# A change to a kernel

A Trainium2 kernel in raw Bass. Each change is traced through the code before it is run; then its result is given, and at the end why.

## The inputs

From the reference program:

~~~python
kernel_name = 'mk_adaln_d1_jaxref_r8_2bd802'
~~~

The reference program's inputs, by name, type and shape:

~~~text
L0_attn_x: float32 [8, 512, 128]
L0_attn_Wqkv: float32 [384, 128]
L0_attn_bqkv: float32 [384]
L0_attn_Wout: float32 [128, 128]
L0_attn_bout: float32 [128]
L0_attn_gamma: float32 [128]
L0_attn_beta: float32 [128]
L0_ffn_ln1_w: float32 [128]
L0_ffn_ln1_b: float32 [128]
L0_ffn_w_qkv: float32 [128, 384]
L0_ffn_w_proj: float32 [128, 128]
L0_ffn_ln2_w: float32 [128]
L0_ffn_ln2_b: float32 [128]
L0_ffn_gate_w: float32 [128, 8]
L0_ffn_gate_b: float32 [8]
L0_ffn_w1: float32 [8, 128, 512]
L0_ffn_w2: float32 [8, 512, 128]
L0_c: float32 [8, 128]
L0_wmod: float32 [128, 768]
~~~

## The kernel

This version passes the check below. Parts that the changes do not touch are left out, as marked.

~~~python
import concourse.bass as bass
from concourse import mybir
from contextlib import ExitStack
import math
F32 = mybir.dt.float32
BF16 = mybir.dt.bfloat16
I32 = mybir.dt.int32
U32 = mybir.dt.uint32
ALU = mybir.AluOpType
ACT = mybir.ActivationFunctionType
AX = mybir.AxisListType.X
P = 128
B = 8
L = 512
D = 128
H = 16
E = D // H
C = L // P
T = B * C
NE = 8
HID = 4 * D
HC = HID // P
MT = T + NE - 1
G = 4
GH = H // G
VW = 32
S = H // 2
KR = 6 * E
HALF = P // 2
# ... lines 30 to 32 left out
HS = D + NE
LAG = 2
Q_PART = (0, 0, 0, 1, 1, 2)
K_PART = (0, 1, 2, 0, 1, 0)
LIN_HALF = [(p // GH) % 2 for p in range(H)]
# ... lines 38 to 48 left out
C_LEFT = C_FIRST + NE
# ... lines 50 to 53 left out
def adaln_kernel(nc, x, wqkv, bqkv, wout, bout, gamma, beta, ln1_w, ln1_b, w_qkv, w_proj,
# ... lines 55 to 62 left out
    with top:
        def sb(name, shape, dt=F32, ctx=top):
            return ctx.enter_context(nc.sbuf_tensor(name, shape, dt))
        k.bank = [top.enter_context(nc.psum_tensor(f"bank{i}", [P, 4 * P], F32)) for i in range(4)]
# ... lines 67 to 71 left out
        k.h_all = sb("h_all", [P, (T + LAG) * HS])
        k.h_tiles = k.h_all[:].rearrange("p (t s) -> p t s", s=HS)
        k.qs = [sb(f"q_stack{i}", [P, S, L], BF16) for i in range(2)]
        k.ks = [sb(f"k_stack{i}", [P, S, L], BF16) for i in range(2)]
# ... lines 76 to 81 left out
        k.w1_all, k.w2_all = arena[:, 0:NE * HID], arena[:, NE * HID:2 * NE * HID]
# ... lines 83 to 86 left out
        k.ident = k.cst[:, C_ID:C_ID + P]
# ... lines 88 to 95 left out
        k.gatew = sb("gatew", [P, NE])
# ... lines 97 to 100 left out
        k.rows = sb("rows", [P, 2 * D])
        k.BV, k.BO = k.rows[:, 0:D], k.rows[:, D:2 * D]
        k.gateb = sb("gateb", [P, NE])
# ... lines 104 to 106 left out
        def tiles(ap, n):
            return ap.rearrange("p (c d) -> p c d", c=n)
# ... lines 109 to 114 left out
        k.tiles, k.rep = tiles, rep
# ... lines 116 to 124 left out
def small_loads(nc, sp, k, sem):
    def row(ap, n):
        return ap.rearrange("(o d) -> o d", o=1).to_broadcast([P, n])
    loads = [
        (k.BO, row(k.bout, D)),
        (k.gatew[:], k.gate_w),
        (k.gateb[:], row(k.gate_b, NE)),
# ... lines 132 to 149 left out
def wait(eng, sem, value):
    if isinstance(value, int) and value <= 0:
        return
    eng.wait_ge(sem, value)
def store_parts(sp, dst, parts, stored):
    sp.dma_start(dst.rearrange("z p l -> p z l"), parts[:]).then_inc(stored, 16)
STACK_LOADS = [(side, half, i) for i in range(3) for side in range(2) for half in range(2)]
N_STACK = len(STACK_LOADS) * 16
def load_stack(eng, k, dram, u, b, side, half, i, loaded):
    n, first = 3 - i, HALF * half + E * (0, 3, 5)[i]
    dst = (k.ks if side else k.qs)[u][first:first + E * n].rearrange("p s l -> p (s l)")
    src = dram[b].rearrange("(z i) (h e s) l -> z h e i s l", z=2, h=2, e=E)[side, half].rearrange(
# ... lines 162 to 177 left out
def attention(nc, k):
    with ExitStack() as ctx, ExitStack() as early:
# ... lines 180 to 183 left out
        qs, ks, vp, ones = k.qs, k.ks, k.vp, k.ones
# ... lines 185 to 213 left out
        d_den, d_on, d_ot = d([C, H]), d([C, D]), d([C, 2 * D])
        gatew, shift = d([NE]), d([P])
        half, cen, sq, gy = d([D]), d([D]), d([D]), d([D])
        nm, ve, rs = d([1]), d([1]), d([1])
        st4, mv4 = d([C, 6]), d([C, 2])
        ve4, nm4, rs4, nb4 = d([C]), d([C]), d([C]), d([C])
        rows_out = k.tiles(k.a_space[:, 5504 - 3 * D * C:], C)
        h = k.h_tiles
        d_nt = k.fq_all[:].rearrange("p (u g q) -> p u g q", u=2, g=G)
        pt = k.places.rearrange("p (r x h f) -> p r x h f", r=2, x=2, h=2)
# ... lines 224 to 269 left out
            return a[:, b * W + c * D:b * W + (c + 1) * D]
        def h_of(b):
            return k.h_tiles[:, b * C:(b + 1) * C, 0:D]
        def row(vector, b):
            return k.rep(k.mod4[:, vector + b * D:vector + (b + 1) * D], C)
        def feature(b, z):
            return k.fq_all[:, b * L:(b + 1) * L] if z == 0 else a_fk[:]
        STEPS = range(-3, B + 1)
        d_s_vp = sem("d_values")
        d_s_m, d_s_mr, d_s_mt, d_s_mc = sem("d_max_scores"), sem("d_maxima"), sem("d_maxima_turned"), sem("d_maxima_copied")
        d_s_row = [sem(f"d_maxima_rows{i}") for i in range(2)]
        d_s_s, d_s_e, d_s_pv, d_s_ne = sem("d_scores"), sem("d_probs"), sem("d_values_summed"), sem("d_numerators_out")
        d_s_ft, d_s_fr, d_s_fo = sem("d_turned"), sem("d_reciprocals"), sem("d_normalised")
        d_s_fb, d_s_fe, d_s_fp, d_s_fh = sem("d_turned_back"), sem("d_output_copied"), sem("d_projected"), sem("d_y_ready")
        d_s_gw, d_s_gp, d_s_gb = sem("d_gate_weights"), sem("d_gate_shift_product"), sem("d_gate_bias")
        d_s_pl, d_s_xn, d_s_xy = sem("d_pool_step"), sem("d_last_normed"), sem("d_rows_ready")
        d_s_st, d_s_mv, d_s_ve = sem("d_end_stats"), sem("d_end_means"), sem("d_end_variances")
        d_s_nm, d_s_rt, d_s_nb = sem("d_end_means_turned"), sem("d_end_rstd"), sem("d_end_shift")
# ... lines 288 to 305 stand in the diff
        def weights_in(eng, z):
            with nc.allow_non_contiguous_dma("columns of biases"):
                for half in range(2):
                    rows_of = k.wqkv[z * D:(z + 1) * D, :].rearrange("(s h e) d -> h e s d", h=2, e=E)
                    bias_of = k.bqkv[z * D:(z + 1) * D].rearrange("(s h e o) -> h e s o", h=2, e=E, o=1)
                    eng.dma_start(wl_raw[64 * half:64 * half + 64, z, :], rows_of[half]).then_inc(w_s_l, 16)
                    eng.dma_start(k.bq2[64 * half:64 * half + 64, z:z + 1], bias_of[half]).then_inc(w_s_l, 16)
        with nc.Block() as block:
            @block.sync
            def _(sp):
                def rows(n):
                    sp.wait_ge(d_s_mc, n + 1)
                    u, g = (n // G) % 2, n % G
                    for half in range(2):
                        r = HALF * half + KR
                        sp.dma_start(qs[u][r:r + 1, 2 * g:2 * g + 2, :], mt[8 * half:8 * half + 8, n % 2, :]
                                     ).then_inc(d_s_row[n % 2], 16)
                def store(f):
                    sp.wait_ge(d_s_xy, f + 1)
                    if f >= END:
                        sp.wait_ge(d_s_xl, f - END + 1)
                    else:
                        sp.wait_ge(d_s_xn, f + 1)
                    sp.dma_start(k.rows_dram[f * P:(f + 1) * P, :], rows_out[:, f % C]).then_inc(k.s_rs[f % C], 16)
# ... lines 330 to 342 left out
                def x_in(first, n, loaded):
                    sp.dma_start(k.tiles(k.x_all[:], T)[:, first * C:(first + n) * C, :],
# ... lines 345 to 363 left out
                for s in STEPS:
                    a, b = s + 1, s - 3
                    if has(a):
# ... lines 367 to 375 left out
                        if a == 0:
# ... lines 377 to 379 left out
                            for u in range(2):
                                for half in range(2):
                                    r = HALF * half + KR
                                    sp.dma_start(ks[u][r:r + 1, :, :], ones[:]).then_inc(w_s_o, 16)
# ... lines 384 to 390 left out
                    if s == B:
                        rows(0)
                    if has(b):
                        softmax_parts_out(b)
                for n in range(NB):
                    b, g = n // G, n % G
                    if n + 1 < NB:
                        rows(n + 1)
# ... lines 399 to 402 left out
                    if G < n < 2 * G - 1:
                        for e in range(NE // 2):
                            weights((n - G - 1) * NE // 2 + e)
# ... lines 406 to 409 left out
                    if n >= G + LAG:
                        store(n - G - LAG)
                for f in range(END - LAG, T):
# ... lines 413 to 416 left out
            def _(pool):
# ... lines 418 to 436 left out
                def x_shifted(b):
                    x = k.tiles(of(k.x_all, b), C)
                    pool.tensor_tensor(x, x, row(k.B_OF, b), ALU.add).then_inc(c_s_z, 1)
                def x_ready(b):
                    x, t = of(k.x_all, b), k.tiles(c_t[:], C)
# ... lines 442 to 445 left out
                    pool.tensor_tensor(x, x, c_t[:], ALU.add).then_inc(c_s_x, 1)
                def h_ready(b):
                    t = k.tiles(c_t[:], C)
# ... lines 449 to 451 left out
                    pool.tensor_tensor(h_of(b), t, row(k.SB_OF, b), ALU.add).then_inc(c_s_h, 1)
# ... lines 453 to 484 left out
                def total(src):
                    w = D // 2
                    while w:
                        done(pool.tensor_tensor(half[:, 0:w], src[:, 0:w], src[:, w:2 * w], ALU.add))
                        after()
                        src, w = half, w // 2
                def row_rest(f):
                    row, gb = rows_out[:, f % C], k.gb_all[:, f // C * D:(f // C + 1) * D]
# ... lines 493 to 495 left out
                    pool.tensor_tensor(row[:, 2 * D:3 * D], k.x_all[:, f * D:(f + 1) * D], gy[:], ALU.add
                                       ).then_inc(d_s_xy, 1)
                def rows_of(f):
                    y = h[:, f, 0:D]
                    pool.wait_ge(d_s_fh, f + 1)
                    wait(pool, d_s_xn, f)
                    wait(pool, d_s_xy, f)
                    total(y)
                    done(pool.tensor_scalar(nm[:], half[:, 0:1], -1.0 / D, None, ALU.mult))
                    after()
                    done(pool.tensor_scalar(cen[:], y, nm[:], None, ALU.add))
# ... lines 507 to 510 left out
                    done(pool.tensor_scalar(ve[:], half[:, 0:1], 1.0 / D, LN_EPS, ALU.mult, ALU.add))
# ... lines 512 to 514 left out
                    wait(pool, d_s_fb, f - C + LAG + 1 if f >= C else 0)
                    wait(pool, k.s_rs[f % C], 16 * (f // C))
                    pool.tensor_scalar(rows_out[:, f % C, 0:D], cen[:], rs[:], None, ALU.mult).then_inc(d_s_xn, 1)
# ... lines 518 to 555 left out
                done(pool.tensor_scalar(gatew[:], k.gatew[:], k.lnw[:, 2:3], None, ALU.mult))
# ... lines 557 to 567 left out
                for n in range(G, NB):
# ... lines 569 to 572 left out
                rows_of(END - 1)
                pool.wait_ge(d_s_ve, 1)
                pool.tensor_scalar(nm4[:], mv4[:, :, 0], -1.0, None, ALU.mult).then_inc(d_s_nm, 1)
# ... lines 576 to 579 left out
                for f in range(END, T):
# ... lines 581 to 584 left out
            def _(pe):
                def products(g):
# ... lines 587 to 591 left out
                    for j in range(GH):
                        for gg in range(2):
                            p = GH * (2 * hp + gg) + j
                            rows = slice(HALF * LIN_HALF[p], HALF * LIN_HALF[p] + KR)
                            last = pe.matmul(b_at[gg][:, j * P:(j + 1) * P],
                                             ks[u][rows, LIN_SLOT[p], c * P:(c + 1) * P],
                                             qs[u][rows, LIN_SLOT[p], c * P:(c + 1) * P], start=True, stop=True)
# ... lines 599 to 624 left out
                def turn(q):
                    pe.wait_ge(s_nt, q + 1)
                    wait(pe, s_on, q)
                    for g in range(G):
                        last = pe.transpose(b_tr[:, g * P:(g + 1) * P], nt[:, q % 2, g * P:(g + 1) * P], k.ident)
                    last.then_inc(s_tr, 1)
                def turn_back(q):
                    pe.wait_ge(s_on, q + 1)
                    wait(pe, s_yc, q)
                    pe.transpose(b_oy[:, 0:P], on[:, q % 2, :], k.ident).then_inc(s_ot, 1)
# ... lines 635 to 646 left out
                def a_turn(a):
                    pe.wait_ge(a_s_xn, a + 1)
                    wait(pe, c_s_r1, 2 * (a - 5) + 1)
                    for c in range(C):
                        last = pe.transpose(b_x[:, c * P:(c + 1) * P], a_xn[:, c * D:(c + 1) * D], k.ident)
# ... lines 652 to 672 left out
                def a_key_turn(a):
                    pe.wait_ge(a_s_ph, 2 * a + 2)
                    for c in range(C):
                        last = pe.transpose(b_y[:, c * P:(c + 1) * P], a_fk[:, c * P:(c + 1) * P], k.ident)
                    last.then_inc(a_s_kt, 1)
                def c_turn(b):
# ... lines 679 to 682 left out
                    for c in range(C):
                        last = pe.transpose(b_x[:, c * P:(c + 1) * P], c_xn[:, c * D:(c + 1) * D], k.ident)
# ... lines 685 to 702 left out
                def max_scores(m, x, bank):
                    b, g = m // G, m % G
                    if g == 0 and x == 0:
                        pe.wait_ge(k.s_stk[b % 2], (B // 2 + b // 2 + 1) * N_STACK)
                    qt, half, slot = x // 4, x % 2, 2 * g + x // 2 % 2
                    rows = half_rows(half, 0)
                    pe.matmul(bank[:], qs[b % 2][rows, slot, qt * P:(qt + 1) * P], ks[b % 2][rows, slot, :],
                              start=True, stop=True).then_inc(d_s_m, 1)
                def turn_maxima(m, bank):
                    pe.wait_ge(d_s_mr, m * 16 + 16)
                    pe.transpose(bank[0:4 * C, 0:P], mx[:, m % 2, :], k.ident).then_inc(d_s_mt, 1)
                def scores(n, kt, i):
                    u, g, x, half = (n // G) % 2, n % G, i // 2, 1 - i % 2
                    if n == 0 and kt == 0:
                        if i == 0:
                            pe.wait_ge(c_s_ht, LATE[0] + 1)
                        elif i == 1:
                            pe.wait_ge(c_s_vc, LATE[0])
                        elif i == 2:
                            pe.wait_ge(c_s_r1, 2 * LATE[0])
# ... lines 723 to 731 stand in the diff
                    pe.wait_ge(d_s_e, n * 16 + 4 * kt + 4)
                    if kt == 0:
                        wait(pe, d_s_ne, n)
                        if g == 0:
                            pe.wait_ge(d_s_vp, (b + 1) * C)
                    for q in range(GH):
                        last = pe.matmul(b_num[VW * q:VW * q + E + 1, :], vp[b % 2][:, kt, GH * g + q, :],
                                         pt[:, kt % 2, q % 2, q // 2, :],
                                         start=(kt == 0), stop=(kt == C - 1), tile_position=(0, VW * q),
                                         skip_group_check=True)
                    last.then_inc(d_s_pv, 1)
                def d_turn(f, bank):
                    u, c = (f // G) % 2, f % G
                    pe.wait_ge(d_s_ne, f // G * G + G)
                    for g in range(G):
                        last = pe.transpose(bank[:, g * P:(g + 1) * P], d_nt[:, u, g, c * P:(c + 1) * P], k.ident)
                    last.then_inc(d_s_ft, 1)
                def d_turn_back(f, bank):
                    pe.wait_ge(d_s_fo, f + 1)
                    last = pe.transpose(bank[:, 0:P], d_on[:, f % C, :], k.ident)
                    if gated(f):
                        pe.wait_ge(d_s_xn, f - LAG + 1)
                        last = pe.transpose(bank[:, P:2 * P], rows_out[:, (f - LAG) % C, 0:D], k.ident)
                    last.then_inc(d_s_fb, 1)
                def d_project(f, bank):
                    pe.wait_ge(d_s_fe, f + 1)
                    last = pe.matmul(bank[:, 0:P], d_ot[:, f % C, 0:D], k.wproj[:], start=True, stop=True)
                    if gated(f):
                        last = pe.matmul(bank[:, P:P + NE], d_ot[:, f % C, D:2 * D], gatew[:], start=True, stop=True)
                    last.then_inc(d_s_fp, 1)
                def gate_shift(bank):
                    pe.wait_ge(d_s_gw, 1)
                    pe.matmul(bank[:, 0:NE], shift[:], k.gatew[:], start=True, stop=True).then_inc(d_s_gp, 1)
                def early_maximum(m):
                    if m == 0:
                        pe.wait_ge(s_am, 2 * B * NL)
                    elif m == 18:
                        pe.wait_ge(s_on, B * C)
                    elif m == 19:
                        pe.wait_ge(s_yc, B * C)
                    wait(pe, d_s_mr, m - 1 if m < 18 else m - 3 if m > 19 else 0)
                    max_scores(m // 16, m % 16, early_bank(m))
                def late_turn(b, bank):
                    pe.wait_ge(c_s_n[2], b + 1)
                    for c in range(C):
                        last = pe.transpose(bank[:, c * P:(c + 1) * P], c_xn[:, c * D:(c + 1) * D], k.ident)
# ... lines 778 to 788 left out
                def bank_of_late_piece(n, kt):
                    if n == 0 and kt == 0:
                        pe.wait_ge(d_s_mr, 2 * 16)
                    elif n == 0:
                        pe.wait_ge(c_s_p1, 2 * LATE[0] + kt - 1)
                    elif n == 1 and kt == 0:
                        pe.wait_ge(c_s_vc, LATE[0] + 1)
                    elif n == 1 and kt == 2:
                        pe.wait_ge(d_s_gb, 1)
                    elif n == 2 and kt == 2:
                        pe.wait_ge(c_s_ht, LATE[1] + 1)
                    elif n == 2 and kt == 3:
                        pe.wait_ge(c_s_p1, 2 * LATE[1] + 1)
                    elif n == 3 and kt == 0:
                        pe.wait_ge(c_s_p1, 2 * LATE[1] + 2)
                    elif n == 3 and kt == 2:
                        pe.wait_ge(c_s_vc, LATE[1] + 1)
                def maximum(n, kt, j):
                    m = (n + 2) * 16 + 4 * kt + j
                    if j < 3:
                        pe.wait_ge(d_s_mr, m - 2)
                    elif n < G and kt != 1:
                        bank_of_late_piece(n, kt)
                    elif kt == 1:
                        pe.wait_ge(d_s_mc, n + 2)
                    elif kt == 2 and n >= G:
                        pe.wait_ge(d_s_fo, n - G + 1)
                    elif kt == 3 and n >= G:
                        pe.wait_ge(d_s_fe, n - G + 1)
                    elif kt == 0 and n > G:
                        pe.wait_ge(d_s_fh, n - G)
# ... lines 820 to 832 stand in the diff
                    elif n:
# ... lines 834 to 840 stand in the diff
                        turn_maxima(n + 1, bank)
                    elif n == 0 and kt == 1:
                        late_query(LATE[0], bank)
                    elif n == 0 and kt == 2:
                        late_key(LATE[0], bank)
                    elif n == 0 and kt == 3:
                        late_value(LATE[0], bank)
                    elif n == 1 and kt == 1:
                        gate_shift(bank)
                    elif n == 2 and kt == 1:
                        late_turn(LATE[1], bank)
                    elif n == 2 and kt == 2:
                        late_query(LATE[1], bank)
                    elif n == 2 and kt == 3:
                        late_key(LATE[1], bank)
                    elif n == 3 and kt == 1:
                        late_value(LATE[1], bank)
                    elif kt == 1 and n >= G:
                        d_turn(n - G, bank)
                    elif kt == 2 and n >= G:
                        d_turn_back(n - G, bank)
                    elif kt == 3 and n >= G:
                        d_project(n - G, bank)
                pe.wait_ge(w_s_v, SILU)
                pe.wait_ge(w_s_k, 32)
                pe.transpose(k.bank[1][:, 0:B], c_silu, k.ident[0:B, 0:B]).then_inc(w_s_t, 1)
                pe.wait_ge(w_s_l, 16 * 8)
                for z in range(2):
                    pe.transpose(k.bank[0][:, z * P:(z + 1) * P], wl_raw[:, z, :], k.ident).then_inc(w_s_t, 1)
                pe.wait_ge(w_s_v, CT)
                for j in range(2):
                    last = pe.matmul(k.bank[2][:, j * B:(j + 1) * B], wm[:, j * D:(j + 1) * D], ct,
                                     start=True, stop=True)
                last.then_inc(w_s_m, 1)
                for s in STEPS:
                    for d in range(NL):
                        g = s * NL + d
                        if s == -2 and d == 2:
                            pe.wait_ge(w_s_b, 16 * 5)
                            pe.transpose(k.bank[4][:, 0:P], wl_raw[:, 2, :], k.ident).then_inc(w_s_t, 1)
                        if s == -2 and d == 5:
                            pe.matmul(k.bank[3][0:B, :], ct, wm[:, 2 * D:NM * D], start=True, stop=True
                                      ).then_inc(w_s_m, 1)
                        if s == -1 and d == 5:
                            pe.wait_ge(w_s_v, WO)
                            pe.transpose(k.bank[0][:, 3 * P:4 * P], wo_pos, k.ident).then_inc(w_s_t, 1)
# ... lines 887 to 922 left out
                        if unit(g + 1):
                            products(g + 1)
                        if unit(g):
                            numerators(g)
                        if s == B:
                            for m in range(4 * d, 4 * d + 4):
                                early_maximum(m)
                            if d == 4:
                                pe.wait_ge(s_nt, B * C)
                                turn_maxima(0, b_num)
                for n in range(NB):
                    for kt in range(C):
                        step(n, kt)
                values(NB - 1, C - 1)
                for f in range(NB - G, NB):
                    wait(pe, d_s_fh, NB - G)
                    d_turn(f, ring[f % C])
                for f in range(NB - G, NB):
# ... lines 941 to 954 stand in the diff
                def masked(g):
                    dve.wait_ge(s_at, g + 1)
                    wait(dve, s_nm, g - 1)
                    for gg in range(2):
                        dve.tensor_tensor(b_am[:, g % 2, gg], k.tiles(b_at[gg][:], GH), k.rep(k.causal, GH),
                                          ALU.mult).then_inc(s_am, 1)
                def state_masked(b):
                    dve.wait_ge(s_sm, b + 1)
                    w = H * (E + 1)
                    for c in range(C - 1):
                        last = dve.tensor_tensor(spad[b % 2][:, c, :].rearrange("p (h w) -> p h w", h=H)[:, :, 0:E + 1],
                                                 b_z[:, c * w:(c + 1) * w].rearrange("p (h w) -> p h w", h=H),
                                                 k.hmask.unsqueeze(2).to_broadcast([P, H, E + 1]), ALU.mult)
                    last.then_inc(s_sp, 1)
                def normalise(q):
                    dve.wait_ge(s_tr, q + 1)
                    heads = b_tr[:].rearrange("p (h w) -> p h w", h=H)
                    dve.reciprocal(den[:, q % 2, :], heads[:, :, E]).then_inc(s_rc, 1)
# ... lines 973 to 976 left out
                def output(q):
# ... lines 978 to 980 left out
                    dve.tensor_tensor(tile(k.v_all, q // C, q % C), b_oy[:, 0:P], k.BO, ALU.add).then_inc(s_yc, 1)
                def stats(src, b, st, mv, ve, s_st, s_mv, s_ve, s_nb):
                    for c in range(C):
                        dve.bn_stats(st[:, c, :], tile(src, b, c)).then_inc(s_st, 1)
# ... lines 985 to 987 left out
                    for c in range(C):
                        dve.bn_aggr(mv[:, c, :], st[:, c, :]).then_inc(s_mv, 1)
                    dve.wait_ge(s_mv, C * (b + 1))
                    dve.tensor_scalar(ve, mv[:, :, 1], LN_EPS, None, ALU.add).then_inc(s_ve, 1)
# ... lines 992 to 997 left out
                def silu():
                    dve.wait_ge(w_s_e, 1)
                    done(dve.tensor_scalar(c_exp, c_exp, 1.0, None, ALU.add))
# ... lines 1001 to 1008 left out
                def positions(dst, src, half):
                    done(dve.tensor_copy(
                        dst.rearrange("p (a h f) -> p a h f", a=2, h=2)[:, :, half, :].rearrange("p a (j e) -> p a j e", e=E),
                        src.rearrange("p (a j h e) -> p a j h e", a=2, h=2, e=E)[:, :, :, half, :]))
                def projection_weights():
# ... lines 1014 to 1017 left out
                    done(dve.tensor_scalar(k.ca1t[:], k.bank[2][:, B:2 * B], 1.0, None, ALU.add))
                    assert step[0] == QUERY
                    dve.wait_ge(w_s_l, 16 * 8)
                    done(dve.tensor_scalar(k.bq2[:, 2:4], k.bq2[:, 0:2], FEAT_EPS, None, ALU.add))
                    dve.wait_ge(w_s_k, 32)
                    done(dve.reduce_sum(k.den_row[:], k.ident[:, E::VW], AX))
# ... lines 1024 to 1028 left out
                    for half in range(2):
                        positions(k.BV, bv_raw, half)
# ... lines 1031 to 1033 left out
                def modulations():
# ... lines 1035 to 1040 left out
                    for half in range(2):
                        positions(wo_pos, wo_raw, half)
                    after()
                    done(dve.tensor_scalar(sgn, sgn, -1.0, None, ALU.add))
# ... lines 1045 to 1054 left out
                    for z in range(2):
                        for half in range(2):
                            done(dve.tensor_copy(
                                k.wsm[:, z * D + 64 * half:z * D + 64 * half + 64].rearrange("p (e s) -> p s e", e=E),
                                ws_raw[:, z * D:(z + 1) * D].rearrange("p (s h e) -> p s h e", h=2, e=E)[:, :, half, :]))
                    for half in range(2):
                        done(dve.tensor_copy(
                            k.wsm[:, 2 * D:3 * D].rearrange("p (g h j e) -> p g h j e", g=G, h=2, e=E)[:, :, half],
                            ws_raw[:, 2 * D:3 * D].rearrange("p (g j h e) -> p g j h e", g=G, h=2, e=E)[:, :, :, half, :]))
# ... lines 1064 to 1071 left out
                def c_stats(b, m):
                    if m == 0:
                        dve.wait_ge(s_yc, C * (b + 1))
                    elif m == 1:
# ... lines 1076 to 1080 left out
                def a_relu(a, z):
                    dve.wait_ge(a_s_ex, 2 * a + z + 1)
                    dve.tensor_scalar(feature(a, z), (b_x, b_y)[z][:], k.bq2[:, 2 + z:3 + z], FEAT_EPS,
                                      ALU.add, ALU.max).then_inc(a_s_rl, 1)
                def a_feature(a, z):
                    dve.wait_ge(a_s_rl, 2 * a + z + 1)
                    dve.scalar_tensor_tensor(feature(a, z), a_ex[:, z, :], 1.0, feature(a, z), ALU.min, ALU.add
# ... lines 1088 to 1092 left out
                def a_values(a):
                    dve.wait_ge(a_s_v, a + 1)
                    dve.tensor_tensor(k.tiles(of(k.v_all, a), C), k.tiles(b_z[:], C), k.rep(k.BV, C), ALU.add
# ... lines 1096 to 1101 left out
                def maximum(m, x, bank):
                    qt, jj, half = x // 4, x // 2 % 2, x % 2
                    col = half * 8 + jj * 4 + qt
                    dve.wait_ge(d_s_m, m * 16 + x + 1)
                    dve.reduce_max(mx[:, m % 2, col:col + 1], bank[:], AX).then_inc(d_s_mr, 1)
# ... lines 1107 to 1113 left out
                def add(f, bank):
                    dve.wait_ge(d_s_fp, f + 1)
                    y = h[:, f, 0:HS if gated(f) else D]
                    dve.tensor_tensor(y, y, bank[:, 0:HS if gated(f) else D], ALU.add).then_inc(d_s_fh, 1)
# ... lines 1118 to 1120 left out
                def gate_bias(bank):
                    dve.wait_ge(d_s_gp, 1)
                    dve.tensor_tensor(h[:, LAG:T + LAG, D:HS], k.rep(bank[:, 0:NE], T), k.rep(k.gateb[:], T), ALU.add
# ... lines 1124 to 1175 left out
                            a_rest(s + 2, 1)
                        if s == B:
                            for m in range(4 * d, 4 * d + 4):
                                maximum(m // 16, m % 16, early_bank(m))
                for n in range(NB):
                    for kt in range(C):
                        if n + 2 < NB:
                            for j in range(4):
                                maximum(n + 2, 4 * kt + j, ring_bank(n, kt, j))
                                if j == 1:
                                    late_piece(n, kt)
                        if n < 2 and kt == 1:
                            c_stats(LATE[1], n + 1)
                        if kt == 3 and n == G:
                            dve.wait_ge(d_s_gb, 1)
                        if kt == 1 and n >= G:
                            d_normalise(n - G, ring_bank(n, kt, 4))
                        if kt == 3 and n >= G:
# ... lines 1194 to 1212 stand in the diff
                    act.wait_ge(s_nm, 2 * q + 2)
                    wait(act, s_tr, q - 1)
                    act.activation(nt[:, q % 2, :], b_nm[:], ACT.Identity, bias=k.den_eps[:]).then_inc(s_nt, 1)
                def output_out(q):
                    act.wait_ge(s_ot, q + 1)
                    act.activation(ot[:, q % 2, :], b_oy[:, 0:P], ACT.Copy).then_inc(s_oc, 1)
                def values(b):
                    act.wait_ge(a_s_vc, b + 1)
                    if b == 0:
                        act.wait_ge(w_s_f, 3)
                    wait(act, s_nm, NL * (b - 1))
                    act.activation(vp[b % 2][:, :, :, 0:E], of(k.v_all, b).rearrange("p (c h e) -> p c h e", c=C, h=H),
                                   ACT.Copy).then_inc(s_vp, 1)
                def a_normed(a):
                    act.wait_ge(a_s_nb, a + 1)
                    wait(act, a_s_tr, a)
                    for c in range(C):
                        last = act.activation(a_xn[:, c * D:(c + 1) * D], tile(k.x_all, a, c), ACT.Identity,
                                              bias=a_nb[:, c:c + 1], scale=a_rs[:, c:c + 1])
                    last.then_inc(a_s_xn, 1)
                def a_h_out(a):
# ... lines 1234 to 1236 left out
                    act.activation(a_ht[:], b_x[:], ACT.Identity, bias=k.sat[:, a:a + 1], scale=k.ca1t[:, a:a + 1]
                                   ).then_inc(a_s_ht, 1)
                def a_exp(a, z):
                    act.wait_ge(a_s_pj, 2 * a + z + 1)
                    act.activation(a_ex[:, z, :], (b_x, b_y)[z][:], ACT.Exp, bias=k.bq2[:, z:z + 1]).then_inc(a_s_ex, 1)
                def a_first_part(a, z):
                    act.wait_ge(a_s_ph, 2 * a + z + 1)
                    wait(act, a_s_ps, 16 * a)
                    act.activation(a_parts[:, 3 * z, :], feature(a, z), ACT.Copy).then_inc(a_s_p1, 1)
                def a_second_part(a, z):
                    act.wait_ge(a_s_r1, 2 * a + z + 1)
                    act.activation(a_parts[:, 3 * z + 1, :], a_r1[:, z, :], ACT.Copy).then_inc(a_s_p2, 1)
                def a_key_out(a):
                    act.wait_ge(a_s_kt, a + 1)
                    act.activation(h_of(a), k.tiles(b_y[:], C), ACT.Copy).then_inc(a_s_kc, 1)
                def c_normed(b, m):
# ... lines 1253 to 1255 left out
                    elif m == 2:
                        wait(act, c_s_tr, b)
                    for c in range(C):
                        last = act.activation((c_xn if m == 2 else c_t)[:, c * D:(c + 1) * D],
                                              tile((k.v_all, k.x_all, k.h_all)[m], b, c), ACT.Identity,
                                              bias=c_nb[:, m, c:c + 1], scale=c_rs[:, m, c:c + 1])
                    last.then_inc(c_s_n[m], 1)
                def c_h_out(b):
                    if b == 0:
                        act.wait_ge(w_s_sm, N_SMALL)
                    act.wait_ge(c_s_tr, b + 1)
                    act.activation(c_ht[:], b_x[:], ACT.Identity, bias=k.lnw[:, 1:2], scale=k.lnw[:, 0:1]
                                   ).then_inc(c_s_ht, 1)
                def c_first_part(b, z):
                    act.wait_ge(c_s_pj, 2 * b + z + 1)
                    wait(act, c_s_ps, 16 * b)
                    act.activation(c_parts[:, 3 * z, :], (b_x, b_z)[z][:], ACT.Copy).then_inc(c_s_p1, 1)
                def c_second_part(b, z):
                    act.wait_ge(c_s_r1, 2 * b + z + 1)
                    act.activation(c_parts[:, 3 * z + 1, :], c_r1[:, z, :], ACT.Copy).then_inc(c_s_p2, 1)
                def c_values_out(b):
                    act.wait_ge(c_s_v, b + 1)
                    act.activation(of(k.v_all, b), b_y[:], ACT.Copy).then_inc(c_s_vc, 1)
                def probs(n, kt, i):
                    x, half = i // 2, 1 - i % 2
                    s = n * 16 + kt * 4 + i
# ... lines 1282 to 1288 stand in the diff
                    act.activation(mt[:, m % 2, :], bank[0:4 * C, 0:P], ACT.Copy, scale=-1.0).then_inc(d_s_mc, 1)
                def d_output_out(f, bank):
                    act.wait_ge(d_s_fb, f + 1)
                    n = 2 * D if gated(f) else D
                    act.activation(d_ot[:, f % C, 0:n], bank[:, 0:n], ACT.Copy).then_inc(d_s_fe, 1)
                def d_numerators_out(n):
                    act.wait_ge(d_s_pv, n * C + C)
                    act.activation(d_nt[:, (n // G) % 2, n % G, :], b_num[:], ACT.Copy).then_inc(d_s_ne, 1)
                def late_out(b, z, bank):
                    act.wait_ge(c_s_pj, 2 * b + z + 1)
                    act.activation(late_f[:, 2 * (b - LATE[0]) + z, :], bank[:], ACT.Copy).then_inc(c_s_p1, 1)
                def late_values_out(b, bank):
                    act.wait_ge(c_s_v, b + 1)
                    act.activation(of(k.v_all, b), bank[:], ACT.Copy).then_inc(c_s_vc, 1)
                def late_h_out(b, bank):
                    act.wait_ge(c_s_tr, b + 1)
                    act.activation(c_ht[:], bank[:], ACT.Identity, bias=k.lnw[:, 1:2], scale=k.lnw[:, 0:1]
                                   ).then_inc(c_s_ht, 1)
                def late_piece(n, kt, i):
                    if i == 1 and n == 0 and kt == 2:
                        late_out(LATE[0], 0, ring_bank(0, 1, 4))
                    elif i == 1 and n == 0 and kt == 3:
                        late_out(LATE[0], 1, ring_bank(0, 2, 4))
                    elif i == 1 and n == 1 and kt == 0:
                        late_values_out(LATE[0], ring_bank(0, 3, 4))
                    elif i == 1 and n == 2 and kt == 2:
                        late_h_out(LATE[1], ring_bank(2, 1, 4))
                    elif i == 1 and n == 2 and kt == 3:
                        late_out(LATE[1], 0, ring_bank(2, 2, 4))
                    elif i == 1 and n == 3 and kt == 0:
                        late_out(LATE[1], 1, ring_bank(2, 3, 4))
                    elif i == 1 and n == 3 and kt == 2:
                        late_values_out(LATE[1], ring_bank(3, 1, 4))
                    elif i == 3 and n == 0 and kt == 2:
                        c_normed(LATE[1], 1)
                    elif i == 3 and n == 1 and kt == 3:
# ... lines 1325 to 1327 left out
                act.activation(c_exp, c_raw, ACT.Exp, scale=-1.0).then_inc(w_s_e, 1)
                for s in STEPS:
                    for d in range(NL):
# ... lines 1331 to 1335 left out
                        if d == 0:
# ... lines 1337 to 1340 left out
                            if s == -1:
                                act.wait_ge(w_s_m, 2)
                                act.activation(mrow[:, 2, :], k.bank[3][0:B, 2 * D:3 * D], ACT.Copy, bias=1.0
                                               ).then_inc(w_s_mr, 1)
                                act.activation(mrow[:, 3, :], k.bank[3][0:B, D:2 * D], ACT.Copy).then_inc(w_s_mr, 1)
# ... lines 1346 to 1385 left out
                            if has(s + 3) and s != -2:
                                a_normed(s + 3)
                            if has(s + 2) and s > -1:
                                a_key_out(s + 2)
                            if has(s - 2) and s < B:
                                c_first_part(s - 2, 0)
                for n in range(NB):
                    for kt in range(C):
                        for i in range(4):
                            probs(n, kt, i)
                            if n < G:
                                late_piece(n, kt, i)
                            if i == 2 and kt == 0 and n:
                                d_numerators_out(n - 1)
                            if i == 1 and kt == 1 and n + 1 < NB:
                                maxima_out(n + 1, ring_bank(n, 0, 4))
                            if i == 1 and kt == 3 and n >= G:
                                d_output_out(n - G, ring_bank(n, 2, 4))
# ... lines 1404 to 1417 stand in the diff
XIN = 18
FIRST_GATHERS = 14
def route(nc, k):
    with ExitStack() as ctx:
        def sb(name, shape, dt=F32):
            return ctx.enter_context(nc.sbuf_tensor(name, shape, dt))
        def sem(name):
            return ctx.enter_context(nc.semaphore(name))
        mx = sb("f_mx", [P, T])
        eq = sb("f_eq", [P, T, NE])
        oh = sb("f_onehot", [P, T, NE])
        mask, sums = sb("f_mask", [P, NE, T]), sb("f_sums", [P, NE, T])
        later = sb("f_later", [P, P])
        over = sb("f_over", [P, NE, T])
        used = sb("f_used", [P, NE])
        end = sb("f_ends", [P, NE])
        base = sb("f_base", [P, NE])
        row = sb("f_row", [P, T, NE])
        place = sb("f_place", [P, T])
        past = sb("f_past", [P, MT, NE])
# ... lines 1438 to 1465 left out
        b_t = [k.bank[2 * R3 + i] for i in range(2)]
# ... lines 1467 to 1470 left out
        FIRST = k.cst[:, C_FIRST:C_FIRST + NE]
# ... lines 1472 to 1481 left out
        def expert_of(eng, j):
            return eng.value_load(expert_i[0:1, j:j + 1], min_val=0, max_val=NE - 1)
        with nc.Block() as block:
            @block.vector
            def _(dve):
# ... lines 1487 to 1492 left out
                def turned_out(j):
                    dve.wait_ge(s_t, j + 1)
                    wait(dve, s_up, j - R4 + 1)
                    dve.tensor_scalar(xt[j % R4], b_t[j % 2][:, 0:P], k.lnw[:, 2:3], k.lnw[:, 3:4], ALU.mult, ALU.add
                                      ).then_inc(s_xt, 1)
                def result(j):
# ... lines 1499 to 1503 left out
                    dve.tensor_tensor(yo[j], gated[j % R3], xin[j % XIN][:, 2 * D:3 * D], ALU.add).then_inc(s_yo, 1)
                lg = k.h_tiles[:, LAG:T + LAG, D:HS]
                done(dve.reduce_max(mx[:], lg, AX))
                after()
                done(dve.tensor_tensor(eq[:], lg, across(mx[:], NE), ALU.is_equal))
# ... lines 1509 to 1513 left out
                dve.tensor_tensor(oh[:], eq[:], across(mx[:], NE), ALU.is_equal).then_inc(s_oh, 1)
                dve.wait_ge(s_pr, 1)
                dve.wait_ge(s_mk, 3)
                done(dve.tensor_tensor_scan(flat(sums[:]), flat(mask[:]), k.bank[1][:, 0:T * NE], 0.0, ALU.mult, ALU.add))
                after()
                count = sums[:, :, T - 1]
                done(dve.tensor_tensor(over[:], across(count, T), k.rep(STARTS[:, 0:T], NE), ALU.is_gt))
# ... lines 1521 to 1523 left out
                done(dve.tensor_tensor_scan(end[:], k.cst[:, C_ONES:C_ONES + NE], used[:], 0.0, ALU.mult, ALU.add))
# ... lines 1525 to 1529 left out
                done(dve.tensor_tensor(row[:], k.tiles(k.bank[0][:, 0:T * NE], T), sums[:].rearrange("p e t -> p t e"),
                                       ALU.add))
                after()
                done(dve.tensor_tensor(row[:], row[:], k.rep(base[:], T), ALU.add))
# ... lines 1534 to 1538 left out
                done(dve.tensor_scalar(begin[:], place[:], -(P - 1) / 2, COARSE, ALU.add, ALU.add))
                after()
                done(dve.tensor_scalar(begin[:], begin[:], -COARSE, None, ALU.add))
# ... lines 1542 to 1549 left out
                done(dve.tensor_tensor(past[:], across(INDEX[:, 0:MT], NE), k.rep(end[:], MT), ALU.is_ge))
# ... lines 1551 to 1553 left out
                done(dve.tensor_scalar(expert[:], expert[:], float(NE - 1), None, ALU.min))
# ... lines 1555 to 1557 left out
                done(dve.tensor_scalar(token[:], k.bank[2][:, MT:2 * MT], -float(P), float(T * P), ALU.mult, ALU.add))
                after()
                done(dve.tensor_tensor(token[:], token[:], k.bank[2][:, 0:MT], ALU.add))
# ... lines 1561 to 1574 left out
            def _(act):
                act.wait_ge(s_in, 1)
                act.activation(ids[:, :, 0, :], inside, ACT.Copy, scale=ROW).then_inc(s_id, 1)
                def weights(j):
                    e = expert_of(act, j)
                    wait(act, s_up, j - R4 + 1)
                    act.activation(w1c[j % R4], k.w1_all[:, bass.ds(e * HID, HID)], ACT.Copy).then_inc(s_w1, 1)
# ... lines 1582 to 1585 left out
                act.wait_ge(k.s_w, 16 * 2 * NE)
# ... lines 1587 to 1623 left out
            def _(pe):
                pe.wait_ge(s_oh, 1)
                pe.wait_ge(s_mk, 3)
                pe.matmul(k.bank[1][:, 0:T * NE], k.cst[:, C_ONES:C_ONES + P], oh[:].rearrange("p t e -> p e t"),
                          start=True, stop=True).then_inc(s_pr, 1)
                pe.matmul(k.bank[0][:, 0:T * NE], later[:], flat(oh[:]), start=True, stop=True).then_inc(s_pr, 1)
# ... lines 1630 to 1636 left out
                def turn(j):
                    pe.wait_ge(s_tr[j % XIN], j // XIN * 16 + 16)
                    wait(pe, s_xt, j - 1)
                    pe.transpose(b_t[j % 2][:, 0:P], xin[j % XIN][:, 0:D], k.ident).then_inc(s_t, 1)
# ... lines 1641 to 1656 left out
                pe.wait_ge(k.s_w, 16 * 2 * NE)
# ... lines 1658 to 1670 left out
def constants():
# ... lines 1672 to 1684 left out
    c[:, C_FIRST:C_FIRST + NE] = NE - np.arange(NE)
# ... lines 1686 to 1703 left out
~~~

## The check

Each version is built for the chip and then run in the instruction-level simulator with its race detector on. The run must end, and the outputs must be finite and agree with the reference within bounds. A version can fail by a data race, a semaphore race, a deadlock, NaN or inf, wrong values, a read of memory that it has not written, or a refusal by the build. The simulator fills memory that was never written with NaN and refuses most reads of bytes that still belong to an earlier tile.

## Change 1, to the kernel above

~~~diff
--- before.py
+++ after.py
@@ -288,18 +288,25 @@
         d_s_xl, d_s_xt, d_s_xc = sem("d_end_normed"), sem("d_end_turned"), sem("d_end_copied")
         d_s_lp, d_s_lo = sem("d_end_gate_products"), sem("d_end_logits")
         END = T - C
+        LAST = END - LAG
         ring = [k.bank[0], k.bank[1], k.bank[3], k.bank[4]]
         b_num = k.bank[2]
         b_s = [k.bank[5], k.bank[6], k.bank[7]]
+        b_t = b_s + ring[2:4]
         NB = B * G
         USES = 5
         SCALE = E ** -0.5
         def ring_bank(n, kt, use):
+            if n >= NB - 2:
+                return ring[kt % 2]
             return ring[((n * C + kt) * USES + use) % len(ring)]
+        def score_bank(s):
+            t = s - (NB - 2) * 16
+            return b_s[s % len(b_s)] if t < 0 else b_t[t % len(b_t)]
         def early_bank(m):
             return ring[m % 2 if m < 16 else m % len(ring)]
         def gated(f):
-            return LAG <= f < END + LAG
+            return LAG <= f < END
         def half_rows(half, extra):
             return slice(HALF * half, HALF * half + KR + extra)
         LATE = (B - 2, B - 1)
@@ -723,9 +730,15 @@
                     if kt == 0 and i == 0:
                         pe.wait_ge(d_s_row[n % 2], n // 2 * 32 + 32)
                     s = n * 16 + kt * 4 + i
-                    wait(pe, d_s_e, s - len(b_s) + 1)
+                    t = s - (NB - 2) * 16
+                    if t < len(b_s):
+                        wait(pe, d_s_e, s - len(b_s) + 1)
+                    elif t < len(b_t):
+                        pe.wait_ge(d_s_mr, NB * 16)
+                    else:
+                        pe.wait_ge(d_s_e, s - len(b_t) + 1)
                     rows = half_rows(half, 1)
-                    pe.matmul(b_s[s % len(b_s)][:], ks[u][rows, 2 * g + x, kt * P:(kt + 1) * P],
+                    pe.matmul(score_bank(s)[:], ks[u][rows, 2 * g + x, kt * P:(kt + 1) * P],
                               qs[u][rows, 2 * g + x, :], start=True, stop=True).then_inc(d_s_s, 1)
                 def values(n, kt):
                     b, g = n // G, n % G
@@ -820,13 +833,17 @@
                     max_scores(n + 2, 4 * kt + j, ring_bank(n, kt, j))
                 def step(n, kt):
                     ahead = n + 2 < NB
-                    scores(n, kt, 0)
+                    if not ahead:
+                        for i in range(4):
+                            scores(n, kt, i)
+                    if ahead:
+                        scores(n, kt, 0)
                     if ahead:
                         maximum(n, kt, 0)
                         maximum(n, kt, 1)
-                    scores(n, kt, 1)
-                    scores(n, kt, 2)
                     if ahead:
+                        scores(n, kt, 1)
+                        scores(n, kt, 2)
                         maximum(n, kt, 2)
                     if kt:
                         values(n, kt - 1)
@@ -834,7 +851,7 @@
                         values(n - 1, C - 1)
                     if ahead:
                         maximum(n, kt, 3)
-                    scores(n, kt, 3)
+                        scores(n, kt, 3)
                     bank = ring_bank(n, kt, 4)
                     pe.wait_ge(d_s_mr, (n + 2) * 16 + 4 * kt + 1 if ahead else NB * 16)
                     if kt == 0 and n + 1 < NB:
@@ -941,14 +958,24 @@
                     d_turn_back(f, ring[f % C])
                 for f in range(NB - G, NB):
                     d_project(f, ring[f % C])
+                for f in range(LAST, END):
+                    pe.wait_ge(d_s_xn, f + 1)
+                    last = pe.transpose(b_s[2][:, (f - LAST) * P:(f - LAST + 1) * P], rows_out[:, f % C, 0:D], k.ident)
+                last.then_inc(d_s_xt, 1)
+                pe.wait_ge(d_s_xc, 1)
+                for f in range(LAST, END):
+                    last = pe.matmul(b_s[1][:, (f - LAST) * NE:(f - LAST + 1) * NE], d_ot[:, f - LAST, D:2 * D], gatew[:],
+                                     start=True, stop=True)
+                last.then_inc(d_s_lp, 1)
                 for f in range(END, T):
                     c = f % C
                     pe.wait_ge(d_s_xl, f - END + 1)
                     last = pe.transpose(b_s[0][:, c * P:(c + 1) * P], rows_out[:, c, 0:D], k.ident)
                 last.then_inc(d_s_xt, 1)
-                pe.wait_ge(d_s_xc, 1)
-                for c in range(C):
-                    last = pe.matmul(b_s[1][:, c * NE:(c + 1) * NE], d_ot[:, c, D:2 * D], gatew[:], start=True, stop=True)
+                pe.wait_ge(d_s_xc, 2)
+                for f in range(END, T):
+                    last = pe.matmul(b_s[1][:, (f - LAST) * NE:(f - LAST + 1) * NE], d_ot[:, f % C, D:2 * D], gatew[:],
+                                     start=True, stop=True)
                 last.then_inc(d_s_lp, 1)
             @block.vector
             def _(dve):
@@ -1194,19 +1221,27 @@
                             add(n - G, ring_bank(n, kt, 4))
                 for f in range(NB - G, NB):
                     d_normalise(f, ring[f % C])
+                def end_stats(c):
+                    dve.wait_ge(d_s_fh, END + c + 1)
+                    dve.bn_stats(st4[:, c, :], h[:, END + c, 0:D]).then_inc(d_s_st, 1)
+                def end_means(c):
+                    dve.wait_ge(d_s_st, c + 1)
+                    dve.bn_aggr(mv4[:, c, :], st4[:, c, :]).then_inc(d_s_mv, 1)
                 for f in range(NB - G, NB):
                     add(f, ring[f % C])
-                for c in range(C):
-                    dve.wait_ge(d_s_fh, END + c + 1)
-                    dve.bn_stats(st4[:, c, :], h[:, END + c, 0:D]).then_inc(d_s_st, 1)
-                for c in range(C):
-                    dve.wait_ge(d_s_st, c + 1)
-                    dve.bn_aggr(mv4[:, c, :], st4[:, c, :]).then_inc(d_s_mv, 1)
+                    if f > END:
+                        end_stats(f - 1 - END)
+                    if f > END + 1:
+                        end_means(f - 2 - END)
+                end_stats(C - 1)
+                end_means(C - 2)
+                end_means(C - 1)
                 dve.wait_ge(d_s_mv, C)
                 dve.tensor_scalar(ve4[:], mv4[:, :, 1], LN_EPS, None, ALU.add).then_inc(d_s_ve, 1)
-                dve.wait_ge(d_s_lp, 1)
-                logits = h[:, END + LAG:T + LAG, D:HS]
-                dve.tensor_tensor(logits, logits, k.tiles(b_s[1][:, 0:C * NE], C), ALU.add).then_inc(d_s_lo, 1)
+                dve.wait_ge(d_s_lp, 2)
+                logits = h[:, LAST + LAG:T + LAG, D:HS]
+                dve.tensor_tensor(logits, logits, k.tiles(b_s[1][:, 0:(T - LAST) * NE], T - LAST), ALU.add
+                                  ).then_inc(d_s_lo, 1)
             @block.scalar
             def _(act):
                 def numerators_out(q):
@@ -1282,7 +1317,7 @@
                     act.wait_ge(d_s_s, s + 1)
                     if i == 0:
                         wait(act, d_s_pv, n * C + kt - 1)
-                    act.activation(pt[:, kt % 2, x, half, :], b_s[s % len(b_s)][:], ACT.Exp, scale=SCALE).then_inc(d_s_e, 1)
+                    act.activation(pt[:, kt % 2, x, half, :], score_bank(s)[:], ACT.Exp, scale=SCALE).then_inc(d_s_e, 1)
                 def maxima_out(m, bank):
                     act.wait_ge(d_s_mt, m + 1)
                     wait(act, d_s_row[m % 2], m // 2 * 32)
@@ -1404,14 +1439,17 @@
                 d_numerators_out(NB - 1)
                 for f in range(NB - G, NB):
                     d_output_out(f, ring[f % C])
+                act.wait_ge(d_s_xt, 1)
+                act.activation(d_ot[:, 0:END - LAST, D:2 * D], k.tiles(b_s[2][:, 0:(END - LAST) * P], END - LAST), ACT.Copy
+                               ).then_inc(d_s_xc, 1)
                 act.wait_ge(d_s_nb, 1)
-                act.wait_ge(d_s_fb, END + LAG)
                 for f in range(END, T):
                     c = f % C
                     act.wait_ge(k.s_rs[c], 16 * (f // C))
                     act.activation(rows_out[:, c, 0:D], h[:, f, 0:D], ACT.Identity, bias=nb4[:, c:c + 1],
                                    scale=rs4[:, c:c + 1]).then_inc(d_s_xl, 1)
-                act.wait_ge(d_s_xt, 1)
+                act.wait_ge(d_s_xt, 2)
+                act.wait_ge(d_s_lp, 1)
                 act.activation(d_ot[:, :, D:2 * D], k.tiles(b_s[0][:], C), ACT.Copy).then_inc(d_s_xc, 1)
 R3 = 3
 R4 = 4
~~~

### Trace

1. Hunks in order.
 - Constants: `LAST`, `b_t` (`b_s` plus `ring[2:4]`), `ring_bank` narrowed to `ring[kt % 2]` for n >= NB-2, `score_bank`, and `gated` ending at END.
 - `scores`: new waits, and the target becomes `score_bank(s)`.
 - `step`: the last two n issue all four scores first.
 - PE tail: two gate groups, using b_s[2], b_s[0], b_s[1], d_s_xt, d_s_xc and d_s_lp.
 - DVE tail: statistics interleaved with `add`; the logits cover six tiles.
 - ACT: `probs` reads `score_bank(s)`; the tail gains an early copy into `d_ot`, and loses `act.wait_ge(d_s_fb, END + LAG)`.

2. Numbers: T = 32, C = G = 4, NB = 32, END = 28, LAST = 26, LAG = 2. `ring` is banks 0, 1, 3, 4. `b_t` is banks 5, 6, 7, 3, 4. For n < 30 the ring index is (5(4n+kt)+use) % 4, so use 4 gives ring[kt]: kt=1 bank 1, kt=2 bank 3, kt=3 bank 4.

3. Score rotation at the switch: s = 480 is t = 0, and 480 % 3 = 0, so bank 5 continues. It waits for d_s_e >= 478, which means s = 477, the previous user of bank 5, has been read. t = 1 and 2 wait for 479 and 480. From t = 5 the wait is s-4, so t = 5 (s = 485) waits for 481, the read of t = 0. The last score is t = 31, in b_t[1]. PE and ACT use the same function. The five-bank rotation closes against its own earlier scores.

4. What lies in banks 3 and 4 when t = 3 and t = 4 first take them? The wait is `pe.wait_ge(d_s_mr, NB * 16)`, 512, which covers every maximum read on DVE. Other contents come from n = 29. Bank 3 held `d_turn_back(25)`, read by `d_output_out(25)`. PE waited for that read through `pe.wait_ge(d_s_fe, f + 1)` = 26 in `d_project(25)`, so bank 3 closes.

5. Bank 4 held `d_project(25)`, written at the end of step(29, 3) with d_s_fp reaching 26. Its reader is DVE `add(25, ring_bank(29, 3, 4))`. On DVE at n=29, kt=3 the code first runs `maximum(n + 2, 4 * kt + j, ...)` for j = 0..3, which brings d_s_mr to 512, and only afterwards `add`. So d_s_mr = 512 can be reached before `add(25)` reads bank 4. The add's own signal is d_s_fh = 26.

6. Does PE see d_s_fh >= 26, directly or through another engine, before scores(30, 1, 0), which is t = 4 into bank 4? PE in step(30, 0) has these waits.
 - scores: d_s_row[0] >= 512, d_s_e >= 478, 479, 480, then d_s_mr >= 512.
 - values(29, 3): d_s_e >= 480.
 - turn_maxima(31): d_s_mr >= 512.
 - scores(30, 1, 0): only d_s_mr >= 512, since t = 4 < 5.
 The last PE wait on d_s_fh was in `maximum` at n = 29, kt = 0, for the value 25.

7. Indirect paths: d_s_e up to 480 comes from ACT through probs(29, 3, 3). The latest related ACT piece is d_output_out(25), which waits for d_s_fb. d_s_row for n = 30 comes from `rows(30)`, behind d_s_mc >= 31 and, from the printed lines, store(22) with d_s_xy >= 23. Neither depends on add(25). Some sync lines are left out, and the verdict does not guess at them. On the printed lines, the PE write of bank 4 and DVE's read of bank 4 are unordered. The Trainium skill's PSUM page says a TensorE write and a VectorE access to one bank and quadrant at the same time is a collision, and that the hardware does not arbitrate.

8. Is the narrowed ring safe at bank 1? In step(30, 1) `d_turn(26)` writes bank 1. In step(30, 3) `d_project(26)` writes bank 1 after d_s_fe >= 27, behind d_s_fo >= 27, so the normalise read is over. Its reader is `add(26)` at n=30, kt=3, signalling d_s_fh = 27. The next writer is `d_turn(27, bank)` in step(31, 1). That body waits only for d_s_ne >= 28. In between PE waits for d_s_e, d_s_row, d_s_mr 512 (long met), and d_s_ne >= 31 in values(31, 0). All but d_s_mr come from ACT or from DMA rows, and none follows add(26). This is a second unordered pair, where formerly kt=1 and kt=3 were on different banks.

9. Bank 0 in the narrowed ring: turn_maxima(31) is read by maxima_out(31), on ACT after probs(30, 1, 1). `d_turn_back(26)` writes bank 0 in step(30, 2), after scores(30, 2, 3) with s = 491 waited for d_s_e >= 487, which is probs(30, 1, 2), later in ACT's strict FIFO. This one closes.

10. Tail, PE and ACT: b_s[2] is written after values(31, 3) waited for d_s_e >= 512, so its scores have been read. Rows 26 and 27 are transposed after d_s_xn >= 27 and 28. ACT copies after d_s_xt >= 1 into d_ot slots 0 and 1; PE multiplies after d_s_xc >= 1. The second copy overwrites all four d_ot slots after d_s_lp >= 1, so the earlier read is over. The removed d_s_fb wait is replaced by d_s_xt >= 1, issued on PE after every `d_turn_back`; matmuls complete in program order.

11. Tail, DVE: the statistics run stats 0, 1, 2, 3 with means 0..3 each after its d_s_st value; means(c) waits c+1. The logits take h[28:34] and b_s[1] columns 0:48, six groups of NE = 8 written in two disjoint ranges after d_s_lp >= 2. `gated` false for f = 28, 29 leaves those gate columns to this add, so each tile gets its product once. Values are consistent.

12. Weighing: waits are all reachable, operands keep their shapes, and values would be right if the timing is kind. The remaining faults are the two unordered PSUM pairs, bank 4 (add(25) against scores(30, 1, 0)) first and bank 1 (add(26) against d_turn(27)) next. Both lack any wait on d_s_fh, so a detector that asks for ordering should report a data race.

Verdict before the run: it fails with a data race (chance of passing: 10 in 100).

### Result

The version failed with a data race.

~~~text
PsumBankConflict: PSUM bank conflict (core 0): PE WRITE(pair0) and the earlier DVE READ(pair0) both use PSUM bank 4, partitions 0-31, and nothing orders them: the earlier instruction is DVE instruction #1259 and engine PE is only synchronized with DVE instructions through #1258.
Prior Instruction I-10037 : DVE TensorTensor wait:S[d_projected]>=26 out=[dt.float32@h_all_set+3400:[[4624, 128], [1, 136]]] in=[dt.float32@h_all_set+3400:[[4624, 128], [1, 136]], dt.float32@pair0_set:[[1024, 128], [1, 136]]] op=AluOpType.add  update:S[d_y_ready]++1
Current Instruction I-7526 :  PE Matmult wait:S[d_maxima]>=512 out=[dt.float32@pair0_set:[[1024, 128], [1, 512]]] in=[dt.bfloat16@q_stack1_set+264192:[[4096, 49], [1, 512]], dt.bfloat16@k_stack1_set+264320:[[4096, 49], [1, 128]]] start_tensor_calc=True stop_tensor_calc=True tile_size=(64, 128) tile_position=(64, 0)  update:S[d_scores]++1
~~~

## Trying a fix

Steps 5 to 7 found it: DVE #1259, waiting `d_projected`>=26, is `add(25)`; the PE matmul waiting only `d_maxima`>=512 is `scores(30, 1, 0)`. Bank 4 needs `d_s_fh` 26 there. Step 8's twin, `d_turn(27)` in bank 1, needs 27.

~~~diff
--- before.py
+++ after.py
@@ -736,4 +736,5 @@
                     elif t < len(b_t):
                         pe.wait_ge(d_s_mr, NB * 16)
+                        pe.wait_ge(d_s_fh, NB - 2 - G)
                     else:
                         pe.wait_ge(d_s_e, s - len(b_t) + 1)
@@ -874,4 +875,6 @@
                         late_value(LATE[1], bank)
                     elif kt == 1 and n >= G:
+                        if not ahead:
+                            pe.wait_ge(d_s_fh, n - G)
                         d_turn(n - G, bank)
                     elif kt == 2 and n >= G:
~~~

The first wait puts `add(25)` before scores enter bank 4, the second puts `add(26)` before `d_turn(27)` rewrites bank 1. Neither can deadlock: `d_project(25)` and `d_project(26)` precede the waits on PE, and DVE needs nothing issued later. Both counts, 26 and 27, end at those adds. The rotation and the wider banks stay. The remaining risk is a tail hazard resting on left-out lines, which the first fault hid. Chance of passing: 86 in 100.

The patched version passed the check.

The run confirms that the two waits together satisfy the race detector and leave values and progress intact; neither hunk was tested alone, and the patched version was not run on a chip. The patch cures the fault and keeps the five-bank rotation. It asks for one order more than the banks need: `scores(30, 0, 3)`, into bank 3, also waits for `add(25)`, which only bank 4 needs. A wait limited to t = 4 would be another place.

## Why change 1 failed

Two engines that touch one PSUM bank and quadrant need an order between them. The message itself applies that rule, and the Trainium skill's PSUM page agrees.

Before the change, scores stayed in banks 5 to 7, and the pieces at kt = 1 and kt = 3 had different banks.

The result on a chip can be wrong: the skill page says such a collision is not arbitrated and returns wrong data, and a score that lands first would be added into y.

The trace in hindsight. Steps 5 and 6 decided it: the maxima count is complete before the add reads its bank, and the last wait on `d_s_fh` stood at 25, one short.

Step 7 passed over unprinted sync lines; the message settles that doubt for bank 4.

The failing run stopped before the bank 1 pair of step 8, so no run showed that fault on its own. On the printed lines the reading of the code stands; whether a left-out sync line also orders that pair, no run shows. The patched version has a wait that orders it either way.

Step 9 closed bank 0 through ACT order: 487 covers probs(30, 1, 2), issued after `maxima_out(31)`. The patched version adds no wait for that bank and passes, which agrees with the step.

To carry over. When a change hands a PSUM bank to a new writer, find the last access to the same quadrants by each other engine, and check that some wait before the write, directly or through another engine, can be met only after that access. The access's own signal serves, and so does the signal of a later compute instruction of the same engine, as in step 9. A semaphore raised by the same engine just before that access does not cover it.
